# A change to a kernel

A Trainium2 kernel in raw Bass for eight cores. Each change is traced through the code before it is run; then its result is given, and at the end why.

## The inputs

From the reference program:

~~~python
kernel_name = 'mk_seq_postln_d1_jaxref_1024_db65d4'
def setup_inputs(seed: int = 0):
    np.random.seed(seed)
    _w = jnp.asarray
    def _L0_attn_setup():
        import jax, jax.numpy as jnp
        import numpy as np
        key = jax.random.key(seed)
        kx, kf = jax.random.split(key)
        x = jax.random.normal(kx, (4, 8192, 1024), dtype=jnp.float32)
        filt = jax.random.normal(kf, (2048,), dtype=jnp.float32)
        return {'x': x, 'filt': filt}
    _L0_attn_in = _L0_attn_setup()
    def _L0_ffn_setup():
        import jax, jax.numpy as jnp
        import numpy as np
        D_IN, D_HID = (1024, 4096)
        def _ternary(key, shape):
            return jax.random.randint(key, shape, -1, 2).astype(jnp.float32)
        def _tlin(x, w, s):
            return jnp.einsum('bsi,oi->bso', x, w) * s
        key = jax.random.key(seed)
        ks = jax.random.split(key, 12)
        inv = lambda fan: 1.0 / np.sqrt(fan).astype(np.float32)
        return {'x': jax.random.normal(ks[0], (4, 2048, D_IN), dtype=jnp.float32), 'w1_w': _ternary(ks[1], (D_HID, D_IN)), 'w1_s': jax.random.uniform(ks[2], (D_HID,), dtype=jnp.float32) * inv(D_IN), 'w2_w': _ternary(ks[3], (D_HID, D_IN)), 'w2_s': jax.random.uniform(ks[4], (D_HID,), dtype=jnp.float32) * inv(D_IN), 'h1_w': _ternary(ks[5], (D_HID, D_HID)), 'h1_s': jax.random.uniform(ks[6], (D_HID,), dtype=jnp.float32) * inv(D_HID), 'h2_w': _ternary(ks[7], (D_HID, D_HID)), 'h2_s': jax.random.uniform(ks[8], (D_HID,), dtype=jnp.float32) * inv(D_HID), 'w3_w': _ternary(ks[9], (D_IN, D_HID)), 'w3_s': jax.random.uniform(ks[10], (D_IN,), dtype=jnp.float32) * inv(D_HID)}
    _L0_ffn_in = _L0_ffn_setup()
    _d = {
        "L0_attn_x": _L0_attn_in["x"],
        "L0_attn_filt": _L0_attn_in["filt"],
        "L0_ffn_w1_w": _L0_ffn_in["w1_w"],
        "L0_ffn_w1_s": _L0_ffn_in["w1_s"],
        "L0_ffn_w2_w": _L0_ffn_in["w2_w"],
        "L0_ffn_w2_s": _L0_ffn_in["w2_s"],
        "L0_ffn_h1_w": _L0_ffn_in["h1_w"],
        "L0_ffn_h1_s": _L0_ffn_in["h1_s"],
        "L0_ffn_h2_w": _L0_ffn_in["h2_w"],
        "L0_ffn_h2_s": _L0_ffn_in["h2_s"],
        "L0_ffn_w3_w": _L0_ffn_in["w3_w"],
        "L0_ffn_w3_s": _L0_ffn_in["w3_s"],
    }
    _x0 = _d["L0_attn_x"]
    _d["L0_attn_x"] = jax.random.normal(jax.random.fold_in(jax.random.key(seed), 1), (4, 4096, 1024), dtype=_x0.dtype)
    del _x0
    return _d
~~~

## The kernel

This version passes the check below. Parts that the changes do not touch are left out, as marked.

~~~python
import numpy as np
import contextlib
import concourse.bass as bass
import concourse.mybir as mybir
from concourse.bass_utils import run_bass_kernel_spmd
F32 = mybir.dt.float32
BF16 = mybir.dt.bfloat16
AF = mybir.ActivationFunctionType
ALU = mybir.AluOpType
TOK = 2048
D = 1024
HID = 4096
L = 2048
NT = TOK // 128
NCH = 32
NP = 2
TP = TOK // NP
TH = TP // 2
NTP = TP // 128
NOG = HID // 128
NIC = D // 128
NB = 16
NSLOT = 3
GSLOT = 6
HST = NB * 4
KPASS = NOG + 2 * HST
G11, G12, G21, G22 = 0, 1, 2, 3
TS = 9
GP1, GP5, GP6, GP2, GP7, GP4, GP3 = ((2 * i + 1, 2 * i + 2) for i in range(7))
NGG = 14
U11, U12, U22 = 1, 2, 9
V11, V12, V22 = 0, 2, 3
XT = (10, 8)
S4, S3, S1, S7 = 4, 5, 6, 7
S6 = (8, 10)
NARR = 11
W3CELL = ((1, 0), (9, 0), (4, 0), (5, 0), (6, 0), (9, 1), (9, 2), (9, 3),
          (7, 0), (1, 1), (4, 1), (5, 1), (6, 1), (7, 1), (1, 2), (4, 2))
YCELL = ((7, 3), (4, 3), (5, 2), (6, 2), (7, 2), (5, 3), (6, 3), (1, 3))
NM = 8
NG = 4
NSTG = 6
NSL = 11
NF = 18
NXF = 3
WARM = 20
SLOT_P = {("Z", 3): 0, ("Z", 2): 1, ("Z", 1): 2, ("Z", 0): 9, ("P", 3): 3, ("P", 2): 4,
          ("P", 1): 5, ("P", 0): 6, ("Q", 2): 7, ("Q", 1): 10, ("Q", 0): 8}
SLOT_AB = {("A", 7): 3, ("B", 6): 7, ("A", 6): 1, ("B", 5): 2, ("A", 5): 9, ("B", 4): 10,
           ("A", 4): 8, ("B", 3): 4, ("A", 3): 5, ("B", 2): 6, ("A", 2): 0, ("B", 1): 7,
           ("A", 1): 3, ("B", 0): 2, ("A", 0): 1, ("B", 7): 0}
SLOT = {**SLOT_P, **SLOT_AB, ("Q", 3): 0}
def chunk_of(n, h):
    return 2 * (2 * NM - 1 - n) + h
def build_nc():
    nc = bass.Bass("TRN2", target_bir_lowering=False)
    x_h = nc.dram_tensor("x", [NCH * 128, D], F32, kind="ExternalInput").ap()
    F_h = nc.dram_tensor("Ft", [128, NF, 128], F32, kind="ExternalInput").ap()
    w12_h = nc.dram_tensor("w12", [NOG, 128, 2048], F32, kind="ExternalInput").ap()
    h1_h = nc.dram_tensor("h1", [HST, 128, 2048], F32, kind="ExternalInput").ap()
    h2_h = nc.dram_tensor("h2", [HST, 128, 2048], F32, kind="ExternalInput").ap()
    w3_h = nc.dram_tensor("w3", [16, 128, 2048], F32, kind="ExternalInput").ap()
    scl_h = nc.dram_tensor("scl", [128, 4 * NOG], F32, kind="ExternalInput").ap()
    s3b_h = nc.dram_tensor("s3b", [128, D], F32, kind="ExternalInput").ap()
    out_h = nc.dram_tensor("out", [TOK, D], F32, kind="ExternalOutput").ap()
    x1b_h = nc.dram_tensor("x1b", [TOK, D], BF16, kind="Internal").ap()
    x1f_h = nc.dram_tensor("x1f", [TOK, D], F32, kind="Internal").ap()
    es = contextlib.ExitStack()
    sem = lambda name: es.enter_context(nc.semaphore(name))
# ... lines 70 to 81 left out
    s_x1T = [sem(f"s_x1T{i}") for i in range(4)]
    s_res = [sem(f"s_res{i}") for i in range(NTP)]
    s_out = [sem(f"s_out{i}") for i in range(NTP)]
    s_eps = sem("s_eps")
    s_fp = sem("s_fp")
# ... lines 87 to 103 left out
    s_comb = sem("s_comb")
    s_y = sem("s_y")
    s_yn = sem("s_yn")
    s_hi = sem("s_hi")
# ... lines 108 to 123 left out
    s_step = sem("s_step")
    s_pw3 = sem("s_pw3")
    sb = lambda name, shape, dt: es.enter_context(nc.sbuf_tensor(name, shape, dt))
    eps = sb("eps", [128, 1], F32)
    warm = sb("warm", [128, 1], F32)
    bsw = sb("bsw", [128, NTP, 12], F32)
    scl = sb("scl_sb", [128, 4 * NOG], F32)
    bst = [sb(f"bst{i}", [128, 12], F32) for i in range(2)]
    mv = [sb(f"mv{i}", [128, 4], F32) for i in range(2)]
    mvc = [sb(f"mvc{i}", [128, 6], F32) for i in range(4)]
    pp = [es.enter_context(nc.psum_tensor(f"pp{i}", [128, 1024], F32)) for i in range(4)]
    es_conv = contextlib.ExitStack()
    cb = lambda name, shape, dt: es_conv.enter_context(nc.sbuf_tensor(name, shape, dt))
# ... lines 137 to 139 left out
    Fall = es_f.enter_context(nc.sbuf_tensor("Fst", [128, NF, 128], F32))
# ... lines 141 to 151 left out
    Wf = es_f.enter_context(nc.sbuf_tensor("Wf", [128, 2, 6, 128], F32))
# ... lines 153 to 163 left out
    ws = es_ws.enter_context(nc.sbuf_tensor("ws", [128, 2, 2560], BF16))
    es_ws.close()
    es_gs = contextlib.ExitStack()
    gsb = es_gs.enter_context(nc.sbuf_tensor("gsb", [128, 2, 1024], BF16))
    gsa = es_gs.enter_context(nc.sbuf_tensor("gsa", [128, 3, 1024], BF16))
    es_gs.close()
    s3b = sb("s3b_sb", [128, D], F32)
    sb("ws_rest", [128, 1536], F32)
    es_v = contextlib.ExitStack()
    Rf = es_v.enter_context(nc.sbuf_tensor("Rf", [128, NARR, 4, D], F32))
    es_v.close()
    R = sb("R", [128, NARR, NB, TH], BF16)
# ... lines 176 to 181 left out
    def slot_of(k):
        j = k % KPASS
        if j >= NOG:
            return (j - NOG) % NSLOT
        r = j // 2
        return 2 * (r if r < 2 else (0, 2, 1)[(r - 2) % 3]) + j % 2
    def loaded(k):
        return 16 * len([u for u in range(k + 1) if slot_of(u) == slot_of(k)])
    def before(k):
        last = [u for u in range(k) if slot_of(u) == slot_of(k)]
        return last[-1] if last else None
# ... lines 193 to 206 left out
    zero = xe[9][:, 0, 0, 0:512]
    def bank(n):
        return pp[n % 8 // 2][:, (n % 2) * 512:(n % 2 + 1) * 512]
    def load_o1(m):
        return NM - 1 - m
    def load_o(m):
        return NM + 2 * (NM - 1 - m)
    def load_e(m):
        return load_o(m) + 1
    def lands(i):
        return 16 * len([u for u in range(2, i + 1) if u % NSTG == i % NSTG])
    def raw(i):
        return stg[i % NSTG]
    def home(kind, i):
        if kind in "ZP":
            return raw(load_o1(2 * i + 1))
        if kind == "Q":
            return raw(load_o1(2 * i + 2))
        return raw(load_o(i) if kind == "A" else load_e(i + 1))
    def parts(kind, i):
        e = xe[SLOT[kind, i]]
        return e[:, 0, :, :], e[:, 1, :, :]
    def y1_home(n):
        return x1f[n // 2 % NXF] if n % 2 == 0 else Pb[NM - 1 - n // 2]
    def filt(r, k):
        return 16 if k == 4 else k // 2 * 8 + (0, 2, 1, 3)[r] * 2 + k % 2
    def last_step(p, q):
        return (p + 1) * 2 * HST - 3 + q
    def tensor_program(t):
        def product(pair, fh, fl, e, c, first, stop, chained=False, halves=range(2)):
            h, l = e[0][:, c, :], e[1][:, c, :]
            for g in halves:
                o = slice(g * 512, (g + 1) * 512)
                t.matmul(pair[:, o], fh, h[:, o], start=first, stop=False, skip_group_check=chained)
                t.matmul(pair[:, o], fh, l[:, o], start=False, stop=False, skip_group_check=chained)
                mm = t.matmul(pair[:, o], fl, h[:, o], start=False, stop=stop, skip_group_check=chained)
            return mm
        def wtap(pair, f, kh, e, c, first, stop, chained=False, halves=range(2)):
            last = 17 if f >= 4 else 16
            fh, fl = (Fh[:, last, :], Fl[:, last, :]) if kh == 2 else (Wh[:, kh, f, :], Wl[:, kh, f, :])
            return product(pair, fh, fl, e, c, first, stop, chained, halves)
        def w_tile(pair, kind, n, taps, chained=False, only=(0, 1, 2)):
            live = [(kh, c) for kh in range(min(taps, NG - n) - 1, -1, -1) for c in range(2) if kh < 2 or c == 0]
            for i, (kh, c) in enumerate(live):
                if kh not in only:
                    continue
                if kh == 0 and c == 0:
                    t.wait_ge(s_lo, split_no[kind, n])
                f = {"Z": 4 + c, "Q": 2 * c + 1, "P": 2 * c}[kind]
                mm = wtap(pair, f, kh, parts(kind, n + kh), c, i == 0 and not chained, i == len(live) - 1, chained)
            return mm
        def ab_tile(m, kind):
            q = 2 * (NM - 1 - m) + (kind == "A")
            if q < 2:
                t.wait_ge(s_pev, 4)
                t.wait_ge(s_podd, 2)
            elif q < 4:
                t.wait_ge(s_pev, 5)
                t.wait_ge(s_podd, 3)
# ... lines 266 to 269 left out
            for i, (k, c) in enumerate(live):
                if k == 0 and c == 0:
                    t.wait_ge(s_lo, split_no[kind, m])
                f = filt(r + c, k)
                mm = product(pp[q % 4], Fh[:, f, :], Fl[:, f, :], parts(kind, m + k), c, i == 0, i == len(live) - 1)
            mm.then_inc(s_ab, 1)
        t.wait_ge(s_zero, 1)
        for i in range(WARM):
# ... lines 278 to 290 left out
        for g in range(2):
            t.wait_ge(s_lo, split_no["Z", 3, 1, g])
            mm = wtap(pp[1], 2, 0, z3, 1, False, True, halves=[g])
        mm.then_inc(s_zb, 1)
        t.wait_ge(s_fp, 4)
        wtap(pp[0], 5, 0, z3, 1, False, False)
# ... lines 297 to 301 left out
        for c in range(2):
            t.wait_ge(s_lo, split_no["P", 3, c])
            mm = wtap(pp[0], 2 * c, 0, parts("P", 3), c, False, c == 1)
        mm.then_inc(s_zp, 1)
        for i in range(4):
            t.matmul(pp[2][:, 0:512], zero[:, 0:128], zero, start=False, stop=False, skip_group_check=True)
        for n in (2, 1, 0):
            a, b = pp[n % 2 * 2 ^ 2], pp[(n % 2 * 2 ^ 2) + 1]
            if n == 1:
                t.wait_ge(s_pev, 2)
                t.wait_ge(s_fneg, 1)
            elif n == 0:
                t.wait_ge(s_pev, 3)
            only = (0,) if n == 2 else (0, 1, 2)
# ... lines 316 to 325 left out
        for p in range(NP):
            for i in range(4):
                t.wait_ge(s_x1T[i], 16 * (p + 1))
            for r in range(NB):
# ... lines 330 to 333 left out
                X, Y, W = ([bank(6 * r + i + w) for w in range(2)] for i in (0, 4, 2))
                def x1T(ic, rows):
                    return R[:, XT[p], 2 * ic + rows, :]
                def tsum(i):
                    return lambda ic: R[:, TS, 4 * i + ic, :]
                def bank_free(i):
                    if p == 0:
                        t.wait_ge(s_take, 13 + i // 2)
                    else:
                        t.wait_ge(s_y, p * 16 - 8 + i + 1)
                def half(bk, a, w, rhs, first=True):
                    for ic in range(4):
                        o = w * 512 + ic * 128
                        mm = t.matmul(bk[w], a[:, o:o + 128], rhs(ic), start=first and ic == 0,
                                      stop=ic == 3, skip_group_check=not first)
                    mm.then_inc(s_gp, 1)
                b11, b21, b22 = lambda ic: x1T(ic, 0), lambda ic: x1T(4 + ic, 0), lambda ic: x1T(4 + ic, 1)
                t.wait_ge(s_wq[slot_of(k)], loaded(k))
                if r < 2:
# ... lines 353 to 379 left out
                for w in range(2):
                    t.wait_ge(s_gt, 6 * n + 3 + w)
                    half(X, wa[:, 1024:2048], w, tsum(2), False)
                for w in range(2):
                    t.wait_ge(s_gt, 6 * n + 5 + w)
                    half(X, wb[:, 1024:2048], w, tsum(3), False)
                for w in range(2):
                    t.wait_ge(s_gc, 4 * n + 1 + w)
                    half(W, sc, w, b22, False)
            for l in range(2):
                for r in range(NB):
                    rr = l * NB + r
                    n = p * 2 * NB + rr
                    for q in range(4):
                        st = 4 * n + q
                        k = p * KPASS + NOG + rr * 4 + q
                        h = slots[slot_of(k)]
                        e = ws[:, (st + 1) % 2, :]
                        t.wait_ge(s_wq[slot_of(k)], loaded(k))
                        products = (
                            (h[:, 1536:2048], S4), (h[:, 0:512], S3), (e[:, 0:512], S1),
                            (e[:, 1024:1536], G11 if l == 0 else U11), (e[:, 512:1024], G22 if l == 0 else U22),
                            (e[:, 2048:2560], S7), (e[:, 1536:2048], S6[p]))
                        if rr == 0:
                            t.wait_ge(s_gsum, p * 13 + min(4 * q + 4, 13))
                        for j, (w, a) in enumerate(products):
                            if q == 0:
                                if rr == 0:
                                    g = p * NB + NB - 1
                                    sem, count = ((s_silu, 4 * g - 3), (s_g, 4 * g - 3), (s_silu, 4 * g + 3), (s_g, 4 * g + 3),
                                                  (s_gc, 4 * g + 3), (s_gc, 4 * g + 4), (s_silu, 4 * g + 1))[j]
                                    t.wait_ge(sem, count)
                                elif j == 0:
                                    if rr == 1:
                                        t.wait_ge(s_g, (p + 1) * 4 * NB)
                                    else:
                                        t.wait_ge(s_comb, 5 * (n - 1))
                                elif j <= 2:
                                    t.wait_ge(s_copy, 2 * (n - 1) + j)
                                else:
                                    t.wait_ge(s_comb, 5 * (n - 1) + j - 2)
                            if j == 2:
                                t.wait_ge(s_wsum, st + 1)
                            if l == 1 and r == 0:
                                t.wait_ge(s_usum, (p * 4 + q) * 5 + (1, 2, 3, 3, 3, 4, 5)[j])
                            for b in range(4):
                                mm = t.matmul(bank(7 * rr + j), w[:, b * 128:(b + 1) * 128], R[:, a, 4 * q + b, :],
                                              start=q == 0 and b == 0, stop=q == 3 and b == 3)
                            if j == 6:
                                mm.then_inc(s_step, 1)
                            elif q == 3:
                                mm.then_inc(s_prod, 1)
            n = (p + 1) * 2 * NB - 1
            t.wait_ge(s_gelu, 4 * n)
            def w3_room(tl, dh):
                if dh == 1:
                    t.wait_ge(s_y, p * 16 + tl + 1)
                elif tl == 0:
                    t.wait_ge(s_comb, 5 * n)
                elif tl <= 2:
                    t.wait_ge(s_copy, 2 * n + tl)
                else:
                    t.wait_ge(s_comb, 5 * n + tl - 2)
            def w3_mm(tl, dh, ic, first, last):
                va = (V11 if tl < 4 else V12, XT[p] if tl < 4 else V22)
                a, q = W3CELL[dh * 8 + ic // 4]
                mm = t.matmul(bank(tl), R[:, va[ic // NB], ic % NB, (tl % 4) * 128:(tl % 4 + 1) * 128],
                              R[:, a, 4 * q + ic % 4, :], start=first, stop=last)
                if last:
                    mm.then_inc(s_pw3, 1)
            early = [i for i in range(NOG) if i % NB < NB - 1]
            for tl in range(4):
                w3_room(tl, 0)
            for c in range(8):
                t.wait_ge(s_w3[c], 16 * (p + 1))
                for tl in range(4):
                    for ic in early:
                        if ic // 4 == c:
                            w3_mm(tl, 0, ic, ic == 0, False)
            t.wait_ge(s_gelu, 4 * n + 4)
            for tl in range(4):
                w3_mm(tl, 0, NB - 1, False, False)
                w3_mm(tl, 0, NOG - 1, False, True)
            for dh in range(2):
                for tl in range(4 if dh == 0 else 0, NTP):
                    w3_room(tl, dh)
                    for ic in range(NOG):
                        if dh == 1 and tl == 0 and ic % 4 == 0:
                            t.wait_ge(s_w3[8 + ic // 4], 16 * (p + 1))
                        w3_mm(tl, dh, ic, ic == 0, ic == NOG - 1)
    def vector_program(v):
        def w_filter0(c):
            f = slice(2 * c, 2 * c + 2)
            v.drain()
            v.tensor_sub(Wf[:, 0, f, :], Fst[:, 4 * c:4 * c + 2, :], Fst[:, 4 * c + 2:4 * c + 4, :])
            v.drain()
            v.tensor_copy(Wh[:, 0, f, :], Wf[:, 0, f, :])
            v.drain()
            v.tensor_sub(Wl[:, 0, f, :], Wf[:, 0, f, :], Wh[:, 0, f, :]).then_inc(s_fp, 1)
        def q_filter0(c):
            v.tensor_sub(Wf[:, 0, 4 + c, :], Wf[:, 0, 2 * c + 1, :], Wf[:, 0, 2 * c, :])
            v.drain()
            v.tensor_copy(Wh[:, 0, 4 + c, :], Wf[:, 0, 4 + c, :])
            v.drain()
            v.tensor_sub(Wl[:, 0, 4 + c, :], Wf[:, 0, 4 + c, :], Wh[:, 0, 4 + c, :]).then_inc(s_fp, 1)
        def w_filter1():
            v.wait_ge(s_fld[2], 16)
            for c in range(2):
                v.tensor_sub(Wf[:, 1, 2 * c:2 * c + 2, :], Fst[:, 8 + 4 * c:10 + 4 * c, :], Fst[:, 10 + 4 * c:12 + 4 * c, :])
            v.drain()
            v.tensor_sub(Wf[:, 1, 4:6, :], Wf[:, 1, 1:4:2, :], Wf[:, 1, 0:4:2, :]).then_inc(s_fd, 1)
        def w_low1():
            v.wait_ge(s_fc, 1)
            v.drain()
            v.tensor_sub(Wl[:, 1, :, :], Wf[:, 1, :, :], Wh[:, 1, :, :]).then_inc(s_fw, 1)
        def last_low():
            v.wait_ge(s_fc, 2)
            v.tensor_sub(Fl[:, 16, :], Fst[:, 16, :], Fh[:, 16, :]).then_inc(s_fd, 1)
        def low_filter():
            v.wait_ge(s_fhi, 1)
            v.tensor_sub(Fl[:, 0:16, :], Fst[:, 0:16, :], Fh[:, 0:16, :]).then_inc(s_flo, 1)
        def lo(kind, i, c=slice(None), g=None):
            e, d = parts(kind, i)
            o = slice(None) if g is None else slice(g * 512, (g + 1) * 512)
            key = (kind, i) + (() if isinstance(c, slice) else (c,)) + (() if g is None else (g,))
            v.wait_ge(s_hi, split_no[key])
            v.tensor_sub(d[:, c, o], home(kind, i)[:, c, o], e[:, c, o]).then_inc(s_lo, 1)
        def p_sum3(c):
            v.wait_ge(s_xsec[c], 16)
            v.tensor_add(raw(0)[:, c, :], raw(0)[:, c, :], raw(1)[:, c, :]).then_inc(s_sum, 1)
        def add_pair(i, j):
            v.drain()
            v.tensor_add(raw(i)[:], raw(i)[:], raw(j)[:]).then_inc(s_sum, 1)
        def landed(i):
            v.wait_ge(s_xld[i % NSTG], lands(i))
        def q_sum(n):
            add_pair(load_o1(2 * n + 2), load_o1(2 * n + 1))
        def p_sum(n):
            landed(load_o1(2 * n))
            add_pair(load_o1(2 * n + 1), load_o1(2 * n))
        def b_sum(m):
            landed(load_o(m))
            add_pair(load_e(m + 1), load_o(m))
        def a_sum(m):
            if m == NM - 1:
                landed(load_o(m))
            landed(load_e(m))
            add_pair(load_o(m), load_e(m))
        def p_odd(n):
            v.wait_ge(s_zb, 4 - n)
            v.wait_ge(s_snap, 3 - n)
            b = pp[(n % 2 * 2 ^ 2) + 1]
            v.tensor_sub(Pb[2 * n + 1][:], b[:], snap[n % 2][:]).then_inc(s_podd, 1)
        def take(n):
            m, y1 = NM - 1 - n // 2, y1_home(n)
            v.wait_ge(s_ab, n + 1)
            v.drain()
            if n % 2 == 0:
                if m % 2 == 0 or m == NM - 1:
# ... lines 539 to 545 left out
        def stats(n):
            src, b = y1_home(n), bst[n % 2]
            v.drain()
            v.bn_stats(b[:, 0:6], src[:, 0:512])
            v.bn_stats(b[:, 6:12], src[:, 512:1024])
            v.drain()
            v.bn_aggr(mvc[n % 4][:, 0:2], b[:]).then_inc(s_var, 1)
        def normal(n):
            m, y1 = mvc[n % 4], y1_home(n)
            v.wait_ge(s_rstd, n + 1)
            v.tensor_scalar(y1[:], y1[:], m[:, 0:1], m[:, 3:4], ALU.subtract, ALU.mult).then_inc(s_x1n, 1)
        def x1_sums(p, h):
            B11, B12, B21, B22 = (R[:, XT[p], 8 * i + 4 * h + j:8 * i + 4 * h + 4:2, :] for i in range(2) for j in range(2))
            T = [R[:, TS, 4 * i + 2 * h:4 * i + 2 * h + 2, :] for i in range(4)]
            f = tmp[1].rearrange("p (a b) -> p a b", a=2)
            v.drain()
            v.tensor_sub(f, B12, B11)
            v.tensor_sub(T[0], B12, B11)
            v.tensor_sub(T[2], B22, B12)
            v.drain()
            v.tensor_sub(f, B22, f)
            v.drain()
            v.tensor_copy(T[1], f)
            v.tensor_sub(T[3], B21, f).then_inc(s_tsum, 1)
        def gate_wsum(p, r):
            n, k = p * NB + r, p * KPASS + 2 * r
            wa, wb = slots[slot_of(k)], slots[slot_of(k + 1)]
            a11, a21, a12, a22 = wa[:, 0:1024], wa[:, 1024:2048], wb[:, 0:1024], wb[:, 1024:2048]
            sa, sd, sc = gs[r % 2]
            if r >= 2:
                v.wait_ge(s_gp, NGG * (n - 2) + GP3[1])
            elif p == 0:
                v.wait_ge(s_ab, 14 + 2 * r)
            else:
                v.wait_ge(s_pw3, p * 16 - 8)
                if r == 1:
                    v.wait_ge(s_out[0], 32 * p)
            v.wait_ge(s_wq[slot_of(k)], loaded(k))
            v.wait_ge(s_wq[slot_of(k + 1)], loaded(k + 1))
            v.drain()
            v.tensor_add(sa, a21, a22)
            v.drain()
            v.tensor_sub(a21, a11, a21)
            v.tensor_sub(sd, sa, a11)
            v.drain()
            v.tensor_sub(sc, a12, sd).then_inc(s_gw, 1)
        v.memset(zero, 0.0).then_inc(s_zero, 1)
# ... lines 593 to 651 left out
        x1_sums(0, 1)
        gate_wsum(0, 0)
        take(NT - 2)
        stats(NT - 2)
        normal(NT - 2)
        take(NT - 1)
        def wsum(st):
            k = st // (2 * HST) * KPASS + NOG + st % (2 * HST)
            h, e = slots[slot_of(k)], ws[:, (st + 1) % 2, :]
            quad = lambda a, b: h[:, a * 512:b * 512]
            v.wait_ge(s_wq[slot_of(k)], loaded(k))
            if st % (2 * HST) < 2:
                v.wait_ge(s_gp, NGG * (st // (2 * HST) * NB + NB - 2 + st % (2 * HST)) + GP3[1])
            else:
                v.wait_ge(s_step, st - 1)
            v.tensor_add(e[:, 0:512], quad(0, 1), quad(3, 4))
            h4 = h[:].rearrange("p (a b c) -> p a b c", a=2, b=2)
            v.tensor_add(e[:, 512:1536].rearrange("p (a c) -> p a c", a=2), h4[:, :, 0, :], h4[:, :, 1, :])
            v.tensor_sub(e[:, 1536:2560], quad(2, 4), quad(0, 2)).then_inc(s_wsum, 1)
        def usum(p, q):
            b = slice(4 * q, 4 * q + 4)
            v.wait_ge(s_gelu, 4 * (p * 2 * NB + 4 * q + 4))
            v.wait_ge(s_step, p * 2 * HST + HST - 3 + q)
            u21 = XT[p]
            v.tensor_sub(R[:, S4, b, :], R[:, u21, b, :], R[:, U11, b, :]).then_inc(s_usum, 1)
            v.tensor_sub(R[:, S3, b, :], R[:, U12, b, :], R[:, U22, b, :]).then_inc(s_usum, 1)
            v.tensor_add(R[:, S1, b, :], R[:, U11, b, :], R[:, U22, b, :]).then_inc(s_usum, 1)
            v.tensor_add(R[:, S7, b, :], R[:, u21, b, :], R[:, U22, b, :]).then_inc(s_usum, 1)
            v.tensor_add(R[:, S6[p], b, :], R[:, U11, b, :], R[:, U12, b, :]).then_inc(s_usum, 1)
        def combine(n, rr):
            m4, m3, m1, m2, m5, m7, m6 = (bank(7 * rr + j) for j in range(7))
            v.wait_ge(s_copy, 2 * n + 1)
            if rr > 0:
                v.wait_ge(s_gelu, 4 * n)
            v.wait_ge(s_prod, 6 * n + 3)
            v.tensor_add(ta, c4, m1)
            v.wait_ge(s_copy, 2 * n + 2)
            v.tensor_add(tbb, c3, m1).then_inc(s_comb, 1)
            v.wait_ge(s_prod, 6 * n + 4)
            v.tensor_add(c4, c4, m2)
            v.drain()
            v.tensor_sub(tbb, tbb, m2).then_inc(s_comb, 1)
            v.wait_ge(s_prod, 6 * n + 5)
            v.tensor_add(c3, c3, m5)
            v.tensor_sub(ta, ta, m5).then_inc(s_comb, 1)
            v.drain()
            v.wait_ge(s_prod, 6 * n + 6)
            v.tensor_sub(ta, ta, m7).then_inc(s_comb, 1)
            v.wait_ge(s_step, 4 * n + 4)
            v.tensor_add(tbb, tbb, m6).then_inc(s_comb, 1)
        def gate(n, i, h, og, arr, b, c):
            v.wait_ge(s_silu, 4 * n + i)
            v.scalar_tensor_tensor(R[:, arr, b, :], h, scl[:, NOG + og:NOG + og + 1], c,
                                   ALU.mult, ALU.mult).then_inc(s_g, 1)
        def add_w(n, r, c, copy, w, group):
            v.wait_ge(s_gt, 6 * n + copy + w)
            v.wait_ge(s_gp, NGG * n + group[w])
            v.tensor_add(c, c, bank(6 * r + 2 + w)).then_inc(s_gc, 1)
        def gate_end(p, r):
            n = p * NB + r
            add_w(n, r, c4, 3, 0, GP3)
            add_w(n, r, e0[p], 3, 1, GP3)
            v.drain()
            gate(n, 4, e0[p], r, G12, r, c4)
        def gate_sums(p, b):
            if b == 0 and p == 0:
                for i in range(NXF):
                    v.wait_ge(s_x1fst[i], 16 * ((NM - 1 - i) // NXF + 1))
                for i in range(3):
                    v.wait_ge(s_x1bst[i], 16 * ((NT - 1 - i) // 3 + 1))
                for i in range(4):
                    v.wait_ge(s_pbst[i], 16)
            if b == 0 and p > 0:
                for tl in range(NTP):
                    v.wait_ge(s_out[tl], 32 * p)
            sums_of(p, b)
        def sums_of(p, b):
            v.drain()
            v.tensor_sub(R[:, S4, b, :], R[:, G21, b, :], R[:, G11, b, :])
            v.tensor_sub(R[:, S3, b, :], R[:, G12, b, :], R[:, G22, b, :])
            v.tensor_add(R[:, S1, b, :], R[:, G11, b, :], R[:, G22, b, :])
            v.tensor_add(R[:, S7, b, :], R[:, G21, b, :], R[:, G22, b, :])
            v.tensor_add(R[:, S6[p], b, :], R[:, G11, b, :], R[:, G12, b, :]).then_inc(s_gsum, 1)
        v.wait_ge(s_scl, 16)
        for p in range(NP):
            for r in range(NB):
                n = p * NB + r
                if r > 0:
                    gate_end(p, r - 1)
                elif p == 0:
                    stats(NT - 1)
                if r + 1 < NB:
                    gate_wsum(p, r + 1)
                else:
                    wsum(p * 2 * HST)
                if 0 < r <= 12:
                    gate_sums(p, r - 1)
                if n == 0:
                    normal(NT - 1)
                v.wait_ge(s_gp, NGG * n + GP2[1])
                gate(n, 1, bank(6 * r + 5), r, G11, r, c3)
                add_w(n, r, e1[p], 5, 0, GP5)
                add_w(n, r, ta, 5, 1, GP5)
                v.drain()
                gate(n, 2, ta, NB + r, G22, r, e1[p])
                v.wait_ge(s_gp, NGG * n + GP4[1])
                gate(n, 3, bank(6 * r + 1), NB + r, G21, r, tbb)
            gate_end(p, NB - 1)
            for rr in range(2 * NB):
                for q in range(4):
                    st = (p * 2 * NB + rr) * 4 + q
                    if st + 1 < (p + 1) * 2 * HST:
                        wsum(st + 1)
                    if rr == 0 and q == 0:
                        sums_of(p, slice(12, 16))
                    if rr == NB - 1 and q in (1, 2):
                        usum(p, q - 1)
                    if rr == NB and q in (0, 1):
                        usum(p, q + 2)
                combine(p * 2 * NB + rr, rr)
            v.wait_ge(s_s3b, 16 * (p + 1))
            for dh in range(2):
                cols = slice(dh * 512, (dh + 1) * 512)
                for tl in range(NTP):
                    m = p * 16 + dh * NTP + tl
                    if dh == 0:
                        v.wait_ge(s_res[tl], 16 * (p + 1))
                    if p + 1 < NP and dh == 1 and tl in (2, 4):
                        if tl == 2:
                            for i in range(4):
                                v.wait_ge(s_x1T[i], 16 * (p + 2))
                            gate_wsum(p + 1, 0)
                        x1_sums(p + 1, (tl - 2) // 2)
                    v.wait_ge(s_pw3, m + 1)
                    z = (ta, tbb)[m % 2] if m % 16 >= 14 else (c4, c3)[m % 2]
                    v.tensor_mul(z, bank(tl), s3b[:, cols]).then_inc(s_y, 1)
                    v.drain()
                    v.tensor_add(y[tl][:, cols], y[tl][:, cols], z)
                    v.drain()
                    v.bn_stats(bsw[:, tl, 6 * dh:6 * dh + 6], y[tl][:, cols])
                    if dh == 1:
                        n = NT + p * NTP + tl
                        m = mv[n % 2]
                        v.drain()
                        v.bn_aggr(m[:, 0:2], bsw[:, tl, :]).then_inc(s_var, 1)
                        v.wait_ge(s_rstd, n + 1)
                        for h in range(2):
                            hc = slice(h * 512, (h + 1) * 512)
                            v.tensor_scalar(y[tl][:, hc], y[tl][:, hc], m[:, 0:1], m[:, 3:4],
                                            ALU.subtract, ALU.mult).then_inc(s_yn, 1)
    def scalar_program(s):
        def hi(kind, i, c=slice(None), o=slice(None)):
            e, _ = parts(kind, i)
            s.activation(e[:, c, o], home(kind, i)[:, c, o], AF.Copy).then_inc(s_hi, 1)
        def hi_z(n):
            i = load_o1(2 * n + 1)
            s.wait_ge(s_xld[i % NSTG], lands(i))
            hi("Z", n)
        def hi_sum(kind, i, sem=None, count=0):
            s.wait_ge(s_sum, sum_no[kind, i])
            if sem is not None:
                s.wait_ge(sem, count)
            hi(kind, i)
        def p_even(n):
            s.wait_ge(s_zp, 4 - n)
            s.activation(Pb[2 * n][:], pp[0 if n == 3 else n % 2 * 2 ^ 2][:], AF.Copy).then_inc(s_pev, 1)
        def snap_q(n):
            s.wait_ge(s_zq, 3 - n)
            if n == 0:
                s.wait_ge(s_podd, 1)
            s.activation(snap[n % 2][:], pp[n % 2 * 2 ^ 2][:], AF.Copy).then_inc(s_snap, 1)
        def rstd(n):
            m = mv[n % 2]
            s.wait_ge(s_var, n + 1)
            s.activation(m[:, 2:3], m[:, 1:2], AF.Ln, bias=eps[:])
            s.drain()
            s.activation(m[:, 3:4], m[:, 2:3], AF.Exp, scale=-0.5).then_inc(s_rstd, 1)
        def conv_rstd(n):
            m = mvc[n % 4]
            s.wait_ge(s_var, n + 1)
            s.activation(m[:, 2:3], m[:, 1:2], AF.Ln, bias=eps[:])
            s.drain()
            s.activation(m[:, 3:4], m[:, 2:3], AF.Exp, scale=-0.5).then_inc(s_rstd, 1)
        def norm(n):
            conv_rstd(n)
            to_bf16(n)
        def to_bf16(n):
            y1 = y1_home(n)
            s.wait_ge(s_x1n, n + 1)
            if n >= 3:
                s.wait_ge(s_x1bst[n % 3], 16 * (n // 3))
            s.activation(x1b[n % 3][:], y1[:], AF.Copy).then_inc(s_x1b, 1)
        s.wait_ge(s_eps, 1)
        s.activation(warm[:], eps[:], AF.Copy)
        for c in range(2):
            for g in range(2):
                s.wait_ge(s_xhalf[c][g], 16)
                hi("Z", 3, c, slice(g * 512, (g + 1) * 512))
        s.wait_ge(s_fd, 1)
        s.activation(Wh[:, 1, :, :], Wf[:, 1, :, :], AF.Copy).then_inc(s_fc, 1)
        for c in range(2):
            s.wait_ge(s_sum, sum_no["P", 3, c])
            hi("P", 3, c)
        hi_z(2)
        s.activation(Fh[:, 16, :], Fst[:, 16, :], AF.Copy).then_inc(s_fc, 1)
        hi_sum("Q", 2)
        s.wait_ge(s_zb, 1)
        s.activation(Pb[7][:], pp[1][:], AF.Copy).then_inc(s_pev, 1)
# ... lines 860 to 903 left out
        def gelu(a, r, src, og, l):
            c = (2 + l) * NOG + og
            s.activation(R[:, a, r, :], src, AF.Gelu, scale=scl[:, c:c + 1]).then_inc(s_gelu, 1)
        s.wait_ge(s_scl, 16)
        for p in range(NP):
            for r in range(NB):
                n = p * NB + r
                X, Y = ([bank(6 * r + i + w) for w in range(2)] for i in (0, 4))
                def silu(buf, src, og):
                    s.activation(buf, src, AF.Silu, scale=scl[:, og:og + 1]).then_inc(s_silu, 1)
                def copy(buf, w, group):
                    s.wait_ge(s_gp, NGG * n + group[w])
                    s.activation(buf, X[w], AF.Copy).then_inc(s_gt, 1)
# ... lines 917 to 919 left out
                for w in range(2):
                    if r > 0:
                        s.wait_ge(s_gc, 4 * n - 1 + w)
                    elif p == 0:
                        s.wait_ge(s_take, 15)
                    else:
                        s.wait_ge(s_y, p * 16 - 8 + 5 + w)
                    copy(Y[w], w, GP1)
                if r > 0:
                    s.wait_ge(s_g, 4 * n)
                elif p > 0:
                    s.wait_ge(s_yn, 2 * p * NTP - 4)
                copy(c4, 0, GP6)
                copy(e0[p], 1, GP6)
                if n == 0:
                    conv_rstd(NT - 1)
                elif r == 0:
                    rstd(NT + p * NTP - 1)
                s.wait_ge(s_gp, NGG * n + GP2[0])
                silu(c3, Y[0], r)
                copy(e1[p], 0, GP7)
                if r == 0 and p > 0:
                    s.wait_ge(s_yn, 2 * p * NTP)
                copy(ta, 1, GP7)
                s.wait_ge(s_gc, 4 * n + 1)
# ... lines 945 to 953 left out
            for rr in range(2 * NB):
# ... lines 955 to 958 left out
                s.wait_ge(s_prod, 6 * n + 1)
                s.activation(c4, bank(7 * rr), AF.Copy).then_inc(s_copy, 1)
                s.wait_ge(s_prod, 6 * n + 2)
                s.activation(c3, bank(7 * rr + 1), AF.Copy).then_inc(s_copy, 1)
                s.wait_ge(s_comb, 5 * n + 2)
                gelu(XT[p], r, c4, NB + r, l)
                s.wait_ge(s_comb, 5 * n + 3)
                gelu((U12, V12)[l], r, c3, r, l)
                s.wait_ge(s_comb, 5 * n + 4)
                gelu((U11, V11)[l], r, ta, r, l)
                s.wait_ge(s_comb, 5 * n + 5)
                gelu((U22, V22)[l], r, tbb, NB + r, l)
            for tl in range(NTP - (p + 1 < NP)):
                rstd(NT + p * NTP + tl)
    def sync_program(s):
        def load_pair(i):
# ... lines 975 to 981 left out
            if i == 0:
                for c in range(2):
                    if c == 1:
                        s.dma_start(Fall[:, 5:9, :], F_h[:, 5:9, :]).then_inc(s_fld[1], 16)
                    for g in range(2):
                        o = slice(g * 512, (g + 1) * 512)
                        s.dma_start(raw(i)[:, c, o], src[:, c, o]).then_inc(s_xhalf[c][g], 16)
            elif i == 1:
                for c in range(2):
                    s.dma_start(raw(i)[:, c, :], src[:, c, :]).then_inc(s_xsec[c], 16)
            else:
                s.dma_start(raw(i)[:], src).then_inc(s_xld[i % NSTG], 16)
        def load_behind(i, kind, k):
            s.wait_ge(s_lo, split_no[kind, k])
            load_pair(i)
        def store_tile(n):
            rows = slice(n * 128, (n + 1) * 128)
            s.wait_ge(s_x1b, n + 1)
            s.dma_start(x1b_h[rows, :], x1b[n % 3][:]).then_inc(s_x1bst[n % 3], 16)
            s.wait_ge(s_x1n, n + 1)
            fin = s_x1fst[n // 2 % NXF] if n % 2 == 0 else s_pbst[NM - 1 - n // 2]
            s.dma_start(x1f_h[rows, :], y1_home(n)[:]).then_inc(fin, 16)
        def transpose_x1(p, i):
            rows = slice(p * TP + i * 256, p * TP + (i + 1) * 256)
            for n in (p * NTP + 2 * i, p * NTP + 2 * i + 1):
                s.wait_ge(s_x1bst[n % 3], 16 * (n // 3 + 1))
            s.dma_start(R[:, XT[p], i // 2:NB:2, (i % 2) * 256:(i % 2 + 1) * 256], x1b_h[rows, :], transpose=True).then_inc(s_x1T[i], 16)
        s.dma_start(Fall[:, 0:5, :], F_h[:, 0:5, :]).then_inc(s_fld[0], 16)
        load_pair(0)
# ... lines 1011 to 1037 left out
        for n in range(8, NT):
            store_tile(n)
        for p in range(NP):
            if p == 0:
                for i in range(NXF):
# ... lines 1043 to 1045 left out
            for i in range(8):
                s.wait_ge(s_w3[i], 16 * (p + 1))
            for tl in range(NTP):
                r = (p * NTP + tl) * 128
                s.wait_ge(s_step, last_step(p, YCELL[tl][1]))
                s.dma_start(y[tl], x1f_h[r:r + 128, :]).then_inc(s_res[tl], 16)
            if p + 1 < NP:
                for i in range(4):
                    transpose_x1(p + 1, i)
            for tl in range(NTP):
                r = (p * NTP + tl) * 128
                for h in range(2):
                    hc = slice(h * 512, (h + 1) * 512)
                    s.wait_ge(s_yn, 2 * (p * NTP + tl) + h + 1)
                    s.dma_start(out_h[r:r + 128, hc], y[tl][:, hc]).then_inc(s_out[tl], 16)
        for tl in range(NTP):
            s.wait_ge(s_out[tl], 32 * NP)
    def gpsimd_program(g):
        def load_slot(k, src):
# ... lines 1065 to 1067 left out
            if j == 3:
                if p == 0:
                    g.wait_ge(s_ab, NT - 1)
                else:
                    g.wait_ge(s_out[1], 32 * p)
            elif j in (6, 7):
                if p > 0:
                    g.wait_ge(s_out[j - 1], 32 * p)
                elif j == 6:
                    for i in range(2):
                        g.wait_ge(s_pbst[i], 16)
# ... lines 1079 to 1081 left out
            u = before(k)
            if u is not None:
                p, j = u // KPASS, u % KPASS
                if j < NOG:
                    g.wait_ge(s_gp, NGG * (p * NB + j // 2) + (GP4 if j % 2 else GP7)[1])
                else:
                    g.wait_ge(s_step, p * 2 * HST + j - NOG + 1)
            g.dma_start(slots[slot_of(k)], src).then_inc(s_wq[slot_of(k)], 16)
        g.dma_start(scl[:], scl_h).then_inc(s_scl, 16)
        for p in range(NP):
            k = p * KPASS
            for j in range(NOG):
                load_slot(k + j, w12_h[j, :, :])
            for j in range(HST):
                load_slot(k + NOG + j, h1_h[j, :, :])
            for j in range(HST):
                load_slot(k + NOG + HST + j, h2_h[j, :, :])
            for j, (a, q) in enumerate(W3CELL):
                if j == 8:
                    g.dma_start(s3b[:], s3b_h).then_inc(s_s3b, 16)
                g.wait_ge(s_step, last_step(p, q))
                g.dma_start(R[:, a, 4 * q:4 * q + 4, :], w3_h[j, :, :].rearrange("p (b c) -> p b c", b=4)).then_inc(s_w3[j], 16)
# ... lines 1104 to 1111 left out
def _host_inputs(L0_attn_x, L0_attn_filt, L0_ffn_w1_w, L0_ffn_w1_s, L0_ffn_w2_w,
# ... lines 1113 to 1123 left out
    F = np.where((jj >= 0) & (jj < L), filt[np.clip(jj, 0, L - 1)], np.float32(0)).astype(np.float32)
    F = np.concatenate([np.eye(128, dtype=np.float32)[:, None, :], F], axis=1)
    w12 = np.stack([f32(w).reshape(2, NB, 128, 2, 4, 128) for w in (L0_ffn_w1_w, L0_ffn_w2_w)])
    w12 = w12.transpose(2, 4, 6, 1, 0, 5, 3)
    hid = lambda w: np.ascontiguousarray(f32(w).reshape(2, NB, 128, 2, 4, 4, 128).transpose(1, 4, 6, 0, 3, 5, 2)).reshape(HST, 128, 2048)
    w3 = f32(L0_ffn_w3_w).reshape(2, 512, 8, 4, 128).transpose(0, 2, 4, 3, 1)
    resh = lambda s: f32(s).reshape(-1, 128).T
    common = {
        "Ft": np.ascontiguousarray(F),
        "w12": np.ascontiguousarray(w12).reshape(NOG, 128, 2048),
        "h1": hid(L0_ffn_h1_w),
        "h2": hid(L0_ffn_h2_w),
        "w3": np.ascontiguousarray(w3).reshape(16, 128, 2048),
        "scl": np.ascontiguousarray(np.concatenate(
            [resh(L0_ffn_w1_s), resh(L0_ffn_w2_s), resh(L0_ffn_h1_s), resh(L0_ffn_h2_s)], axis=1)),
        "s3b": np.ascontiguousarray(np.broadcast_to(f32(L0_ffn_w3_s)[None, :], (128, D))),
    }
    in_maps = []
# ... lines 1142 to 1150 left out
def kernel(**inputs):
    in_maps = _host_inputs(**inputs)
    nc = build_nc()
    res = run_bass_kernel_spmd(nc, in_maps, core_ids=list(range(8)))
    out = np.empty((4, 4096, D), np.float32)
    for c in range(8):
        b, h = c // 2, c % 2
        for n in range(NT):
            r = chunk_of(n, h) * 128
            out[b, r:r + 128] = res.results[c]["out"][n * 128:(n + 1) * 128]
    return out
~~~

## The check

Each version is built for the chip and then run in the instruction-level simulator with its race detector on. The run must end, and the outputs must be finite and agree with the reference within bounds. A version can fail by a data race, a semaphore race, a deadlock, NaN or inf, wrong values, a read of memory that it has not written, or a refusal by the build. The simulator fills memory that was never written with NaN and refuses most reads of bytes that still belong to an earlier tile.

## Change 1, to the kernel above

~~~diff
--- before.py
+++ after.py
@@ -447,6 +447,14 @@
                               R[:, a, 4 * q + ic % 4, :], start=first, stop=last)
                 if last:
                     mm.then_inc(s_pw3, 1)
+            def w3_quarter(tl, dh, ic, h):
+                va = (V11 if tl < 4 else V12, XT[p] if tl < 4 else V22)
+                a, q = W3CELL[dh * 8 + ic // 4]
+                cols = slice(256 * h, 256 * h + 256)
+                mm = t.matmul(bank(tl - h)[:, cols], R[:, va[ic // NB], ic % NB, (tl % 4) * 128:(tl % 4 + 1) * 128],
+                              R[:, a, 4 * q + ic % 4, cols], start=ic == 0, stop=ic == NOG - 1)
+                if ic == NOG - 1:
+                    mm.then_inc(s_pw3, 1)
             early = [i for i in range(NOG) if i % NB < NB - 1]
             for tl in range(4):
                 w3_room(tl, 0)
@@ -463,6 +471,13 @@
             for dh in range(2):
                 for tl in range(4 if dh == 0 else 0, NTP):
                     w3_room(tl, dh)
+                    if p == NP - 1 and dh == 1 and tl == NTP - 1:
+                        for h in range(2):
+                            if h == 1:
+                                t.wait_ge(s_y, p * 16 + NTP + tl)
+                            for ic in range(NOG):
+                                w3_quarter(tl, dh, ic, h)
+                        continue
                     for ic in range(NOG):
                         if dh == 1 and tl == 0 and ic % 4 == 0:
                             t.wait_ge(s_w3[8 + ic // 4], 16 * (p + 1))
@@ -740,11 +755,13 @@
                     gate_end(p, r - 1)
                 elif p == 0:
                     stats(NT - 1)
-                if r + 1 < NB:
+                if r == NB - 1:
+                    wsum(p * 2 * HST)
+                elif not (r == 1):
                     gate_wsum(p, r + 1)
-                else:
-                    wsum(p * 2 * HST)
-                if 0 < r <= 12:
+                if r == 2:
+                    gate_sums(p, 0)
+                if 1 < r <= 12:
                     gate_sums(p, r - 1)
                 if n == 0:
                     normal(NT - 1)
@@ -753,6 +770,8 @@
                 add_w(n, r, e1[p], 5, 0, GP5)
                 add_w(n, r, ta, 5, 1, GP5)
                 v.drain()
+                if r == 1 and r < NB - 1:
+                    gate_wsum(p, r + 1)
                 gate(n, 2, ta, NB + r, G22, r, e1[p])
                 v.wait_ge(s_gp, NGG * n + GP4[1])
                 gate(n, 3, bank(6 * r + 1), NB + r, G21, r, tbb)
@@ -782,11 +801,14 @@
                                 v.wait_ge(s_x1T[i], 16 * (p + 2))
                             gate_wsum(p + 1, 0)
                         x1_sums(p + 1, (tl - 2) // 2)
-                    v.wait_ge(s_pw3, m + 1)
                     z = (ta, tbb)[m % 2] if m % 16 >= 14 else (c4, c3)[m % 2]
-                    v.tensor_mul(z, bank(tl), s3b[:, cols]).then_inc(s_y, 1)
-                    v.drain()
-                    v.tensor_add(y[tl][:, cols], y[tl][:, cols], z)
+                    for h in range(2 if m == 16 * NP - 1 else 1):
+                        o = slice(256 * h, 256 * h + 256) if m == 16 * NP - 1 else slice(0, 512)
+                        to = y[tl][:, dh * 512 + o.start:dh * 512 + o.stop]
+                        v.wait_ge(s_pw3, m + 1 + h)
+                        v.tensor_mul(z[:, o], bank(tl - h)[:, o], s3b[:, dh * 512 + o.start:dh * 512 + o.stop]).then_inc(s_y, 1)
+                        v.drain()
+                        v.tensor_add(to, to, z[:, o])
                     v.drain()
                     v.bn_stats(bsw[:, tl, 6 * dh:6 * dh + 6], y[tl][:, cols])
                     if dh == 1:
~~~

### Trace

1. The hunks in order.
 - Hunk 1 adds `w3_quarter(tl, dh, ic, h)`: a 256-column matmul into `bank(tl - h)`, with one `s_pw3` increment per h.
 - Hunk 2 uses it for p=1, dh=1, tl=7, with a `s_y` wait before h=1.
 - Hunk 3 drops the early `gate_wsum(p, 2)` at r=1 and moves `gate_sums(p, 0)` from r=1 to r=2.
 - Hunk 4 puts `gate_wsum(p, 2)` before gate 2 of r=1.
 - Hunk 5 makes the Vector tail loop over h, two halves when m=31, touching z, `bank(7)`, `bank(6)`, `s3b`, `y[7]`, `s_pw3` and `s_y`.

2. Operands of `w3_quarter`. TP=1024 and TH=512, so `R[:, a, 4*q + ic % 4, cols]` has 512 columns, and cols is 0:256 or 256:512. For dh=1 the cell index `dh * 8 + ic // 4` runs 8..15, as in `w3_mm`; the stationary choice `va` is the same expression. The output h=0 goes to `bank(7)[:, 0:256]` and h=1 to `bank(6)[:, 256:512]`. Each lies inside one 2 KiB bank and is fp32. The weights were awaited at dh=1, tl=0 through `s_w3[8 + ic // 4]`, earlier on the same queue, so `continue` skips no wait: that wait is conditional on tl == 0.

3. PSUM room. Is bank 7 free for h=0? `w3_room(7, 1)` still runs and waits `s_y >= 16+7+1 = 24`, the multiply of m=23, which read bank 7 for dh=0. Is bank 6 free for h=1? Its last reader is m=30 (dh=1, tl=6), whose multiply brings `s_y` to 31. The added wait is `p * 16 + NTP + tl` = 16+8+7 = 31. Equal, so the read has finished.

 While the h=1 matmuls write bank 6, Vector reads bank 7 for h=0; while h=0 matmuls write bank 7, Vector may be reading bank 6 for m=30. The Trainium skill's PSUM page says different banks do not collide, and here the two engines are always on different ones.

4. Accumulation. Per h the 32 ic values run with `start=ic == 0` and `stop=ic == NOG - 1`. The PSUM page says that a first matmul clears the written-bits of the whole bank. Could h=1's start destroy an open group? Bank 6 held only tl=6's group, stopped and read; h=0 is in bank 7. Nothing open is cleared. The unwritten halves, `bank(7)[:, 256:512]` and `bank(6)[:, 0:256]`, are not read for m=31, as step 5 shows.

5. Vector tail at m=31, with `16 * NP - 1` = 31.
 - h=0: wait `s_pw3 >= 32`, multiply `bank(7)[:, 0:256]` by `s3b[:, 512:768]` into z 0:256, drain, add into `y[7][:, 512:768]`.
 - h=1: wait 33, multiply `bank(6)[:, 256:512]` by `s3b[:, 768:1024]` into z 256:512, drain, add into `y[7][:, 768:1024]`.

 Tensor increments: 31 after tl=6, 32 on h=0's last matmul, 33 on h=1's. The TensorE page says that matmuls complete in program order, so 32 does mean h=0. The sole producer makes the count unambiguous.

 Does h=1's multiply collide with h=0's add, having no drain between? Add 0 touches z 0:256 and y 512:768; multiply 1 writes z 256:512. Disjoint. The drain before `bn_stats` follows both adds. The name `m` is rebound to `mv[...]` only after the h loop, so the integer is intact inside it.

6. Ordinary m in the rewritten tail. range(1), o = 0:512, wait `m + 1`, `bank(tl)[:, 0:512]`, `s3b[:, dh*512:dh*512+512]`. These are the former operands. z is selected before the wait rather than after, a Python-only effect. For m=14, 15 and 30, 31 z remains ta or tbb.

7. Does the extra `s_y` increment upset anyone? Between halves `s_y` becomes 32, then 33. Later printed thresholds such as `p * 16 - 8 + 5 + w` belong to p=1 and peak at 14 on Scalar; Tensor's are at most 31. Circular wait? Tensor h=1 needs m=30's multiply, which needs `s_pw3` 31, issued earlier. Vector h=1 needs Tensor h=1. No cycle.

8. Reordering of `gate_wsum(p, 2)`. Branches: r=0 calls it for 1; r=1 skips; r=2..14 call r+1; r=15 calls `wsum`. The late call under `r == 1 and r < NB - 1` gives r+1=2, so each runs once and `s_gw` still counts in order. k = p*KPASS+4 and +5 sit in slots 0 and 1. The function retains its waits: `s_gp >= NGG * (n - 2) + 14`, met since `gate_end(p, 0)` awaited the same count, then both `s_wq`.

 Could the s_wq wait deadlock? The loads for k=4, 5 wait for round 0's GP7 and GP4 in the printed lines, with k=3 ahead of them waiting on `s_ab` or `s_out[1]`. Round 1's `gate_wsum` already needed k=3. None depends on gates 2 or 3 of round 1. Lines of `load_slot` left out are not guessed at.

9. Neighbours of the late call. It writes slots 0 and 1 and `gs[0]`; gate 2 reads ta and `e1[p]`. The drain after `add_w` precedes it, so gate 2 still comes after the drained ta. Readers of `gs[0]` from round 0 ended at GP3[1], awaited. Tensor round 1 uses slots 2, 3 and `gs[1]`, so it needs no result of this call; gates 2 and 3 come later but Tensor's round 1 products do not wait for round 2's weights.

10. `gate_sums(p, 0)` now runs at r=2, directly before `gate_sums(p, 1)`. Inputs for b=0 were completed by `gate_end(p, 0)` at r=1, and b=1's by `gate_end(p, 1)` at the start of r=2; `sums_of` opens with a drain. Increments: b=0..11, then `slice(12, 16)`: 13, matching `p * 13 + min(4 * q + 4, 13)`, in unchanged order.

11. The waits that go with that move are the real question. At p=0, the `s_x1fst`, `s_x1bst` and `s_pbst` waits now follow gates 1 to 3 of r=1 and `gate_end(0, 1)`. Do those write bytes still being stored from x1f, x1b or Pb? They write `R[:, 0..3, 1, :]`. In the earlier version, block 0 of all four arrays is already written ahead of these waits (gates 1 to 3 at r=0, `gate_end(0, 0)` at r=1). The first writes to blocks 0 to 11 of arrays 4 to 8 are the sums, and they retain the waits. Block 1 is the adjacent 1 KiB. Most of the pipeline buffers printed or implied are multiples of 2 KiB, so block 1 likely shares block 0's old occupant; the overlay addresses are in left-out lines, so this is not fully proved.

12. At p=1 the moved waits are `s_out[tl]`. y lives at YCELL: arrays 4..7 and (1, 3), which is array 1 blocks 12..15. Round 1 gates write block 1 of arrays 0..3, clear of all. Scalar's `e0[p]`, `e1[p]`, c3, c4, ta were already written at r=0 ahead of the waits. Slots on y cells have their own `s_out` waits in `load_slot`.

13. Weighing. The tail split has matching counts at 31, 32 and 33, with the bank 6 reuse closed by `t.wait_ge(s_y, p * 16 + NTP + tl)`. The riskiest new access is the r=1 gates' write to block 1 ahead of the store waits, supported by block 0 being written there already, with the overlay unseen. No fault was followed to a failure; the forecast is a pass.

Verdict before the run: it passes the check (chance of passing: 87 in 100).

### Result

The version passed the check. It also gave the right result on a Trainium2 chip.

## Why change 1 passed

A near version failed with a data race:

~~~text
PsumBankConflict: PSUM bank conflict (core 0): DVE READ(pp3) and the earlier PE WRITE(pp3) both use PSUM bank 7, partitions 0-31, and nothing orders them: the earlier instruction is PE instruction #10963 and engine DVE is only synchronized with PE instructions through #10942.
Prior Instruction I-12685 :  PE Matmult out=[dt.float32@pp3_set+768:[[1024, 128], [1, 256]]] in=[dt.bfloat16@R_set+59648:[[90112, 128], [1, 256]], dt.bfloat16@R_set+27008:[[90112, 128], [1, 128]]] start_tensor_calc=False stop_tensor_calc=False tile_size=(128, 128) tile_position=(0, 0) 
[cut]
~~~

From that version to this one:

~~~diff
--- before.py
+++ after.py
@@ -452,5 +452,5 @@
                 a, q = W3CELL[dh * 8 + ic // 4]
                 cols = slice(256 * h, 256 * h + 256)
-                mm = t.matmul(bank(tl)[:, cols], R[:, va[ic // NB], ic % NB, (tl % 4) * 128:(tl % 4 + 1) * 128],
+                mm = t.matmul(bank(tl - h)[:, cols], R[:, va[ic // NB], ic % NB, (tl % 4) * 128:(tl % 4 + 1) * 128],
                               R[:, a, 4 * q + ic % 4, cols], start=ic == 0, stop=ic == NOG - 1)
                 if ic == NOG - 1:
@@ -474,4 +474,6 @@
                     if p == NP - 1 and dh == 1 and tl == NTP - 1:
                         for h in range(2):
+                            if h == 1:
+                                t.wait_ge(s_y, p * 16 + NTP + tl)
                             for ic in range(NOG):
                                 w3_quarter(tl, dh, ic, h)
@@ -805,5 +807,5 @@
                         to = y[tl][:, dh * 512 + o.start:dh * 512 + o.stop]
                         v.wait_ge(s_pw3, m + 1 + h)
-                        v.tensor_mul(z[:, o], bank(tl)[:, o], s3b[:, dh * 512 + o.start:dh * 512 + o.stop]).then_inc(s_y, 1)
+                        v.tensor_mul(z[:, o], bank(tl - h)[:, o], s3b[:, dh * 512 + o.start:dh * 512 + o.stop]).then_inc(s_y, 1)
                         v.drain()
                         v.tensor_add(to, to, z[:, o])
~~~

The easiest break was the overlap of the two halves of m=31. Vector reads half 0 after `v.wait_ge(s_pw3, m + 1 + h)` reaches 32, while TensorE goes straight on to half 1.

In the near version both halves used `bank(tl)`, bank 7. Its message shows this: the PE write at `pp3_set+768` is column 256 of bank 7, with 256 columns, so half 1. It is PE instruction #10963, while DVE is synchronized only through #10942. The DVE reader is not printed in full, but the counts name it. The write's moving operand `R_set+59648` is 7*8192 + 4*512 + 256, array 7, block 4, which is `W3CELL[13]` and ic=20, the 21st matmul of half 1. So #10942 is half 0's last matmul, where `s_pw3` reaches 32, and the reader that waited for it is half 0's `tensor_mul`. Disjoint columns give no protection: the message and the skill's PSUM page both judge by bank and 32-partition quadrant, and the page says the chip raises an error and may return wrong data.

Here `bank(tl - h)` puts half 1 in bank 6, in both the matmul and the multiply, so the engines work in different banks. Bank 6 still had a reader, m=30's multiply, which raises `s_y` to 31. `t.wait_ge(s_y, p * 16 + NTP + tl)` is 16+8+7 = 31, so half 1 starts only after that read. Half 0's bank 7 is cleared by `w3_room`, which waits for 24, the multiply of m=23. What happens without the `s_y` wait alone was not run.

The trace in hindsight. One clause proves false, without effect on the verdict: step 9 says that the late `gate_wsum` writes slots 0 and 1, but of the slots it writes only `a21`, the second half of slot 0; it only reads slot 1 (`a12`, `a22`). Step 3 decided the case: separate banks for the halves, and 31 as the count that frees bank 6. Recounted: `s_pw3` 31, 32, 33; `s_gsum` 12 single blocks plus one slice, 13; slots 0 and 1 for the late `gate_wsum`. Step 11 rested on a guess about left-out overlay addresses ("multiples of 2 KiB"), and step 8 partly on left-out lines of `load_slot`. The simulator pass shows no race there in the simulated run, and the chip run gave the right result; neither shows the overlay addresses themselves.

To carry over. When one PSUM result is split so that VectorE drains one part while TensorE computes the next, check that the parts lie in different banks (disjoint columns are not enough), and that the bank borrowed for the later part waits for its previous reader.
